# A change to a kernel

A Trainium2 kernel in raw Bass. Each change is traced through the code before it is run; then its result is given, and at the end why.

## The inputs

The reference program's inputs, by name, type and shape:

~~~text
L0_attn_x: float32 [1, 2048, 512]
L0_attn_ln1_g: float32 [512]
L0_attn_ln1_b: float32 [512]
L0_attn_ln2_g: float32 [512]
L0_attn_ln2_b: float32 [512]
L0_attn_tm_g: float32 [512]
L0_attn_tm_b: float32 [512]
L0_attn_time_decay: float32 [512]
L0_attn_time_first: float32 [512]
L0_attn_Wk: float32 [512, 512]
L0_attn_Wv: float32 [512, 512]
L0_attn_Wr: float32 [512, 512]
L0_attn_Wo: float32 [512, 512]
L0_attn_bo: float32 [512]
L0_attn_cm_g: float32 [512]
L0_attn_cm_b: float32 [512]
L0_attn_Wck: float32 [512, 2048]
L0_attn_Wcv: float32 [2048, 512]
L0_attn_Wcr: float32 [512, 512]
L0_ffn_gate_w: float32 [512, 32]
L0_ffn_e_bias: float32 [32]
L0_ffn_Wu: float32 [32, 512, 256]
L0_ffn_Wd: float32 [32, 256, 512]
L0_ffn_Wsu: float32 [512, 1024]
L0_ffn_Wsd: float32 [1024, 512]
~~~

## The kernel

This version passes the check below. Parts that the changes do not touch are left out, as marked.

~~~python
import concourse.bass as bass
from concourse import mybir
from contextlib import ExitStack
F = mybir.dt.float32
R = mybir.dt.float32r
HALF = mybir.dt.float16
I32 = mybir.dt.int32
U32 = mybir.dt.uint32
ALU = mybir.AluOpType
ACT = mybir.ActivationFunctionType
AX = mybir.AxisListType.X
P = 128
T, H = 2048, 512
NT = T // P
BT = 4
NB = NT // BT
# ... lines 17 to 20 left out
SI = 1024
NSI = SI // P
E, EI, TOPK, GROUPS = 32, 256, 4, 4
# ... lines 24 to 26 left out
GROUP = 12
# ... lines 28 to 35 left out
    def __init__(self, engine, sem, base=0):
        self.engine, self.sem, self.base, self.k = engine, sem, base, 0
# ... lines 38 to 45 left out
    engine.nop(nofuse=True)
def program(nc, a, out, scratch):
    ctx = ExitStack()
    sem_names = {}
    def sem(name):
        if name not in sem_names:
            sem_names[name] = ctx.enter_context(nc.semaphore(name))
        return sem_names[name]
    def at(name, shape, dt, kb):
        return nc.alloc_sbuf_tensor_at(name, shape, dt, offset=SBUF0 + int(kb * KB))
    with ctx:
# ... lines 57 to 65 left out
        ident = at("ident", [P, P], F, 200.5)
# ... lines 67 to 78 left out
        wck = [[at(f"wck_{s}{q}", [P, C, BLK], R, 32 * n + 8 * q) for q in range(4)] for n, s in enumerate(("hi", "lo"))]
        wcr = [at(f"wcr_{s}", [P, C, H], R, 64 + 8 * n) for n, s in enumerate(("hi", "lo"))]
# ... lines 81 to 92 left out
        mix = [[at(f"mix_{s}{n}", [P, C, BLK], R, kb) for s, kb in zip(("hi", "lo"), kbs)]
               for n, kbs in enumerate(((136, 144), (128, 172.5)))]
        wr = [at(f"wr_{s}", [P, C, H], R, kb) for s, kb in (("hi", 152.5), ("lo", 164.5))]
        wcv = [[at(f"wcv_{s}{n}", [P, C, H], R, kb) for s, kb in zip(("hi", "lo"), kbs)]
# ... lines 97 to 103 left out
        chain_f = at("chain_f", [P, 3, 12], F, 184)
        chain_i = at("chain_i", [P, 2, 12], I32, 184.25)
        tm_g, tm_b, decay, tf_g, om_g, tf_b, dsum, dwb, vm = (at(name, [P, C], F, 184.5 + n / 32) for n, name in enumerate(
            ("tm_g", "tm_b", "decay", "tf_g", "om_g", "tf_b", "dsum", "dwb", "vm")))
        r2 = at("r2", [P, NT], F, 184.8125)
        nm2 = at("nm2", [P, NT], F, 184.875)
        bns0, bns1 = (at(name, [P, 4, 6], F, 185 + n / 4) for n, name in enumerate(("bns0", "bns1")))
        bna0, bna1 = (at(name, [P, 4, 2], F, 185.125 + n / 4) for n, name in enumerate(("bna0", "bna1")))
        vring = at("vring", [P, 4, 2 * H], R, 80)
        g2b = at("g2b", [P, 4, H], F, 96)
        f1 = at("f1", [P, 2, BT, H], F, 104)
        f2 = at("f2", [P, BT, H], F, 120)
        hb = at("hb", [P, BT, H], F, 128)
        xcT = [at(f"xcT_{s}", [P, C, BLK + 1], R, 136 + 8.0625 * n) for n, s in enumerate(("hi", "lo"))]
        rc = at("rc", [P, BT, H], F, 152.5)
        ra = at("ra", [P, 2, BLK], F, 160.5)
        ksp = [at(f"ksp_{s}", [P, 2, BLK], R, 164.5 + 4 * n) for n, s in enumerate(("hi", "lo"))]
        hT = [at(f"hT_{c}", [P, 2, BLK], R, kb) for c, kb in enumerate((172.5, 176.5, 196, 186))]
        gw = [at(f"gw_{s}", [P, C, E], R, 180.5 + 0.5 * n) for n, s in enumerate(("hi", "lo"))]
        gwf = at("gwf", [P, C, E], F, 181.5)
        sgT = at("sgT", [E, BLK], F, 182)
        tmp = at("tmp", [P, BT, H], F, 186)
        scores = at("scores", [P, NT, E], F, 194)
        wsu = [at(f"wsu_{s}", [P, C, SI], R, 16 * n) for n, s in enumerate(("hi", "lo"))]
        wsd = [at(f"wsd_{s}", [P, NSI, H], R, 32 + 16 * n) for n, s in enumerate(("hi", "lo"))]
        hTb = at("hTb", [P, 2, 2, C, BLK], R, 64)
        so = at("so", [P, BT, H], F, 112)
        raw3 = [at("raw3a", [P, 2, C * 2 * P], F, 120), at("raw3b", [P, 2, C * 2 * P], F, 96)]
        big = [at(f"big{n}", [P, NT, E], F, kb) for n, kb in enumerate((186, 188, 190, 192, 196, 198))]
        cmp4 = at("cmp4", [P, E, E], F, 186)
        hot_p = at("hot_p", [P, 2, NT, P], HALF, 172.5)
        hot_q = at("hot_q", [P, 2, NT, SLOT_TILES], HALF, 152.5)
        iota_p = at("iota_p", [P, P], F, 180.5)
        iota_q = at("iota_q", [P, SLOT_TILES], F, 181)
        token = at("token", [P, NT], F, 181.375)
        four = at("four", [P, NT], F, 181.4375)
        before = at("before", [P, GROUPS, GROUPS], F, 181.5)
        top8 = at("top8", [P, NT, 8], F, 181.5625)
        ebias = at("ebias", [P, E], F, 182.0625)
        small = at("small", [P, 8, NT * GROUPS], F, 182.1875)
        smi = at("smi", [P, 2, NT * GROUPS], I32, 184.1875)
        slot_i = at("slot_i", [P, TOPK, NT], I32, 184.6875)
        share = at("share", [P, NT, E], F, 158.5)
        ends_i = at("ends_i", [P, E], I32, 185.1875)
        owner_i = at("owner_i", [P, SLOT_TILES], I32, 185.3125)
        passes_i = at("passes_i", [P, 2], I32, 185.6875)
        ids = at("ids", [P, SLOT_TILES], I32, 206.0)
        rows_i = at("rows_i", [P, SLOT_TILES], I32, 206.5)
        spare = at("spare", [P, SLOT_TILES], F, 207)
        hot_f = at("hot_f", [P, NT, SLOT_TILES], HALF, 96)
        wu4 = at("wu4", [P, 4, C * EI], F, 120)
        wd4 = at("wd4", [P, 4, EI // P * H], F, 136)
        XRING, YRING = 6, 4
        xg = [at(f"xg{n}", [P, H + E], F, 2.125 * n + (96 if n < 3 else 64)) for n in range(XRING)]
# ... lines 158 to 165 stand in the diff
        bank = [ctx.enter_context(nc.psum_tensor(f"bank{i}", [P, 512], F)) for i in range(8)]
        block = ctx.enter_context(nc.Block())
        RSQRT_STEPS = 3 + 9
        def rsqrt_of(dve, st, v, y, half, magic, t):
            st.do(nc.vector.tensor_scalar(half, v.bitcast(I32), 1, None, ALU.logical_shift_right))
            st.sync()
            st.do(nc.vector.tensor_scalar(magic, half, -1.0, float(0x5F3759DF), ALU.mult, ALU.add))
            st.sync()
            st.do(nc.vector.tensor_copy(y, magic.bitcast(F)))
            for _ in range(3):
                st.sync()
                st.do(nc.vector.scalar_tensor_tensor(out=t, in0=y, scalar=-0.5, in1=y, op0=ALU.mult, op1=ALU.mult))
                st.sync()
                st.do(nc.vector.tensor_tensor(t, t, v, ALU.mult))
                st.sync()
                st.do(nc.vector.scalar_tensor_tensor(out=y, in0=t, scalar=1.5, in1=y, op0=ALU.add, op1=ALU.mult))
            st.sync()
        def rsqrt(dve, st, v, y):
            rsqrt_of(dve, st, v, y, nsci[:, 0], nsci[:, 1], nsc[:, 15])
        STATS_STEPS = 2 * BT + 1
        def stats(dve, st, src, eps):
            for j in range(BT):
                st.do(nc.vector.bn_stats(bns[:, j], src[:, j]))
            st.sync(apart=True)
            for j in range(BT):
                st.do(nc.vector.bn_aggr(bna[:, j], bns[:, j]))
            st.sync()
            st.do(nc.vector.tensor_scalar(nsc[:, 1], bna[:, :, 1], eps, None, ALU.add))
            st.sync()
        SETS = ((0, 1), (2, 3, 4, 5), (6, 7, 8, 9), (10, 11, 12, 13), (14, 15))
        f1_flat = f1[:].rearrange("p a j d -> p (a j) d")
        def xt(t):
            return f1_flat[:, t] if t < 8 else xq[:, t - 8]
        def flat(m):
            return m[:].rearrange("p c n -> p (c n)")
        SPLITS = {"wr": wr, "wcr": wcr, **{f"wck{q}": [wck[0][q], wck[1][q]] for q in range(4)},
                  **{f"wcv{q}": wcv[q // 2] for q in range(4)}}
        SPLIT_ORDER = ("wr", "wcv0", "wck0", "wcr", "wcv1", "wcv2", "wck1", "wck2", "wck3", "wcv3")
        def split_count(name):
            return SPLIT_ORDER.index(name) + 1
        def raw_loaded(name):
            return ("wcv_raw", 16 * int(name[3]) + 16) if name.startswith("wcv") else (f"{name}_raw", 16)
        def act_hi(act, name):
            hi, lo = SPLITS[name]
            loaded, count = raw_loaded(name)
            act.wait_ge(sem(loaded), count)
            nc.scalar.activation(flat(hi), flat(raws[name]), ACT.Copy).then_inc(sem("whi"), 1)
        def dve_lo(dve, name):
            hi, lo = SPLITS[name]
            dve.wait_ge(sem("whi"), split_count(name))
            nc.vector.tensor_tensor(flat(lo), flat(raws[name]), flat(hi), ALU.subtract).then_inc(sem("wlo"), 1)
        def dve_params(dve, st):
            dve.wait_ge(sem("pt_in"), 16 * 4)
            st.do(nc.vector.tensor_tensor(tf_g[:], tf[:], tm_g[:], ALU.mult))
# ... lines 220 to 333 left out
        def act_mix_hi(act, b, c):
            hi, lo = mix[b % 2]
            act.wait_ge(sem("mix_in"), b * C + c + 1)
            nc.scalar.activation(hi[:, c], mx[b % 2][:, c], ACT.Copy).then_inc(sem("mixhi_in"), 1)
# ... lines 338 to 406 left out
        def stage1_gpsimd(pool):
# ... lines 408 to 411 left out
            nc.gpsimd.memset(ident[:], 0.0).then_inc(sem("cst"), 1)
# ... lines 413 to 415 left out
            nc.gpsimd.affine_select(out=ident[:], in_=ident[:], compare_op=ALU.not_equal, fill=1.0, base=0,
# ... lines 417 to 429 left out
        def pe_turn(pe, b, *chunks):
            for c in chunks:
                if b * C + c >= 2:
                    pe.wait_ge(sem("mix_in"), b * C + c - 1)
                for j in range(BT):
                    i = nc.tensor.transpose(bank[4 + c % 2][:, j * P:(j + 1) * P],
                                            xt(b * BT + j)[:, c * P:(c + 1) * P], ident[:])
                i.then_inc(sem("tr_in"), 1)
        def pe_gate(pe, b, *tiles):
            hilo = mix[b % 2]
            for j in tiles:
# ... lines 441 to 444 left out
                split_product(bank[6 + t % 2][:], lambda s, c: hilo[s][:, c, j * P:(j + 1) * P],
# ... lines 446 to 492 left out
        def split_product(dst, lhs, rhs, n):
            parts = [(0, 0), (0, 1), (1, 0)]
            for c in range(n):
                for k, (l, r) in enumerate(parts):
                    i = nc.tensor.matmul(dst, lhs(l, c), rhs(r, c), start=c == 0 and k == 0,
                                         stop=c == n - 1 and k == 2)
            return i
# ... lines 500 to 524 left out
        def stage1_sync(sp):
            for name, credit in (("u_in", 4), ("h_st", 16), ("kc_free", 2), ("klo_in", 2), ("vc_done", 2),
                                 ("loTH_in", 8), ("ht_st", 16),
                                 ("bs_st", 16), ("xt4", 2), ("u4", 2), ("r4", 2), ("at4", 2), ("al4", 2),
# ... lines 529 to 626 left out
        def dve_tail_a(dve, b):
            dve.wait_ge(sem("vc_done"), 2 + NCI * (b + 1))
# ... lines 629 to 649 left out
        def stage2_vector(dve, front):
# ... lines 651 to 667 left out
            with dve.Fori(1, NB - 1) as b:
# ... lines 669 to 682 left out
        def act_hi_xc(act, b, first=False):
# ... lines 684 to 686 left out
            else:
                for s in range(2):
                    nc.scalar.activation(xcT[s][:, :, 0:1], xcT[s][:, :, BLK:BLK + 1], ACT.Copy).then_inc(sem("carry2"), 1)
                act.wait_ge(sem("carry2"), 2 + 2 * b)
            for c in range(C):
                act.wait_ge(sem("trT_in"), b * C + c + 1)
                nc.scalar.activation(xcT[0][:, c, 1:BLK + 1], bank[6 + c % 2][:], ACT.Copy).then_inc(sem("hiT_in"), 1)
# ... lines 694 to 698 left out
        def act_inner(act, n, i, router=None):
            act.wait_ge(sem("kc_in"), n + 1)
            act.wait_ge(sem("klo_in"), n + 1)
            nc.scalar.activation(ra[:, i % 2], bank[4 + i % 2][:], ACT.Relu).then_inc(sem("kc_free"), 1)
            act.wait_ge(sem("kc_free"), n + 3)
            nc.scalar.activation(ra[:, i % 2], ra[:, i % 2], ACT.Square).then_inc(sem("sq"), 1)
            if router is not None:
                act_router_before(act, router, i)
            act.wait_ge(sem("sq"), n + 1)
            act.wait_ge(sem("vc_done"), n + 1)
            nc.scalar.activation(ksp[0][:, i % 2], ra[:, i % 2], ACT.Copy).then_inc(sem("khi_in"), 1)
        def act_hi_h(act, b, c):
            act.wait_ge(sem("trH_in"), b * C + c + 1)
            act.wait_ge(sem("ht_st"), 16 * C * b + 16)
            nc.scalar.activation(hT[c][:, 0], bank[6 + c % 2][:], ACT.Copy).then_inc(sem("hiTH_in"), 1)
# ... lines 714 to 720 left out
        def act_router_behind(act, b, i):
# ... lines 722 to 724 left out
            if i == TH_AT + 2:
                wait_apart(act, sem("tsc_in"), b + 1)
                nc.scalar.activation(scores[:, bass.ds(b * BT, BT)].rearrange("p j e -> p (j e)"), bank[6][:, 0:BT * E],
                                     ACT.Copy).then_inc(sem("sc_in"), 1)
        EARLY = {0: "wcv2", 1: "wck1", 2: "wck2", 3: "wck3", 5: "wcv3"}
        def act_block2(act, b, first=False, last=False):
# ... lines 731 to 740 left out
        def stage2_scalar(act):
            act.wait_ge(sem("gwf_in"), 16)
            nc.scalar.activation(gw[0][:], gwf[:], ACT.Copy).then_inc(sem("gwhi"), 1)
            act_block2(act, 0, first=True)
            act.wait_ge(sem("wst"), 32 * 4)
            with act.Fori(1, NB - 1) as b:
                act_block2(act, b)
            act_block2(act, NB - 1, last=True)
# ... lines 749 to 752 left out
        def stage2_gpsimd(pool):
            with pool.Fori(0, NB) as b:
                for i in range(NCI):
                    pool_inner(pool, b * NCI + i, i)
        def pe_inner_up(pe, n, i, weights, rhs):
            pe.wait_ge(sem("kc_free"), n + 1)
            split_product(bank[4 + i % 2][:], lambda s, c: weights[s][:, c, i * P:(i + 1) * P],
                          rhs, C).then_inc(sem("kc_in"), 1)
        def pe_inner_down(pe, n, i, last, rhs):
            pe.wait_ge(sem("klo_in"), n + 3)
            for j in range(BT):
                for k, (l, r) in enumerate(((0, 0), (0, 1), (1, 0))):
                    m = nc.tensor.matmul(bank[j][:], ksp[l][:, i % 2, j * P:(j + 1) * P], rhs(r),
                                         start=i == 0 and k == 0, stop=i == last and k == 2)
            m.then_inc(sem("vc_done"), 1)
# ... lines 768 to 774 left out
        def pe_turn_norm(pe, b, c):
            if c >= 2:
                pe.wait_ge(sem("loTH_in"), 8 + b * C + c - 1)
            for j in range(BT):
                m = nc.tensor.transpose(bank[6 + c % 2][:, j * P:(j + 1) * P], hb[:, j, c * P:(c + 1) * P], ident[:])
            m.then_inc(sem("trH_in"), 1)
        def pe_inner(pe, b, i, n, up, down, router, rc_done=None):
            if router and i == TH_AT + 2:
                pe.wait_ge(sem("sg_in"), b + 1)
            up(i)
            if router and i == TH_AT:
# ... lines 786 to 789 left out
            if router and i == TH_AT + 1:
                pe_logits(pe, b, 2)
                pe_logits(pe, b, 3)
            if i >= 2:
                down(i - 2)
            if router and i == TH_AT:
                pe.wait_ge(sem("kc_free"), n + 3)
# ... lines 797 to 800 left out
            if router and i == TH_AT + 2:
                pe_scores(pe, b)
        def pe_scores(pe, b):
            wait_apart(pe, sem("sg_in"), b + 1)
            for j in range(BT):
                m = nc.tensor.transpose(bank[6][:, j * E:(j + 1) * E], sgT[:, j * P:(j + 1) * P], ident[0:E, 0:E])
            m.then_inc(sem("tsc_in"), 1)
        def pe_turn_xc(pe, b, c):
# ... lines 809 to 814 left out
            for j in range(BT):
                m = nc.tensor.transpose(bank[6 + c % 2][:, j * P:(j + 1) * P], rows[:, j, c * P:(c + 1) * P], ident[:])
            m.then_inc(sem("trT_in"), 1)
        def pe_block2(pe, b, first=False, last=False):
            pe.wait_ge(sem("loT_in"), b * C + C)
            for j in range(BT):
                if j >= 2:
                    pe.wait_ge(sem("rc_in"), b * BT + j - 1)
                split_product(bank[6 + j % 2][:], lambda s, c: xcT[s][:, c, 1 + j * P:1 + (j + 1) * P],
                              lambda s, c: wcr[s][:, c], C).then_inc(sem("rcp_in"), 1)
            def down(i):
# ... lines 826 to 833 left out
            for i in range(NCI):
                pe_inner(pe, b - 1, i, b * NCI + i, up, down, not first, b * BT + BT)
            for i in (NCI - 2, NCI - 1):
                if not last:
# ... lines 838 to 840 left out
                down(i)
        def stage2_tensor(pe):
# ... lines 843 to 848 left out
            with pe.Fori(1, NB - 1) as b:
                pe_block2(pe, b)
            pe_block2(pe, NB - 1, last=True)
# ... lines 852 to 863 left out
        def sp_block2(sp, b, first=False, last=False):
            def ring(i):
                n = b * NCI + i
                if not (first and i < 4):
                    wait_apart(sp, sem("vc_done"), n - 1)
                if first and i % 4 == 0:
                    sp.wait_ge(sem("wst"), 32 * max(2, i // 4 + 1))
                sp.dma_start(vring[:, i % 4].bitcast(F), wcv_d[i]).then_inc(sem(f"vr_in{i % 4}"), 16)
            if not last:
                wait_apart(sp, sem("trT_in"), b * C + C)
                if first:
                    sp.wait_ge(sem("sum0_in"), BT)
                sp.dma_start(f2[:], z_rows[bass.ds(b + 1, 1)].rearrange("a p j d -> p (a j) d")).then_inc(sem("zl_in"), 16)
            for i in range(4):
                ring(i)
            if not first:
                sp_tail2(sp, b - 1)
                if not last:
                    wait_apart(sp, sem("xp_st"), 16 * b)
                    sp.dma_start(f1[:, bass.ds((b + 1) & 1, 1)].rearrange("p a j d -> p (a j) d"),
                                 x_rows[bass.ds(b + 1, 1)].rearrange("a p j d -> p (a j) d")).then_inc(sem("x2_in"), 16)
            if first:
                store_wcv(sp, 2)
            ring(4)
            if first:
                sp.wait_ge(sem("wst"), 32 * 3)
                sp_raw(sp, "wcv3", wcv_rows[3])
            if not first:
                sp_hT(sp, b - 1)
            for i in range(5, NCI):
                if first and i == 9:
                    store_wcv(sp, 3)
                ring(i)
        def stage2_sync(sp):
            gates_stored(sp)
            sp_block2(sp, 0, first=True)
            with sp.Fori(1, NB - 1) as b:
                sp_block2(sp, b)
            sp_block2(sp, NB - 1, last=True)
        N3 = NB * NCI
        BETWEEN_AT = 2
        def pe_block3(pe, b, router=False, between=None):
            pe.wait_ge(sem("hb_in"), 16 * b + 16)
            def down(i):
                if i == 0:
                    if b == 0:
                        pe.wait_ge(sem("u_in"), NB * BT + 4)
                    else:
                        pe.wait_ge(sem("sh_in"), b * BT)
                pe.wait_ge(sem(f"wsd_lo{i // 4}"), i % 4 // 2 + 1)
                pe_inner_down(pe, N3 + b * NSI + i, i, NSI - 1, lambda s: wsd[s][:, i])
            rhs = lambda s, c: hTb[:, bass.ds(b & 1, 1), s, c].rearrange("p a t -> p (a t)")
            def up(i):
                pe.wait_ge(sem(f"wsu_lo{i // 4}"), i % 4 // 2 + 1)
                pe_inner_up(pe, N3 + b * NSI + i, i, wsu, rhs)
            for i in range(NSI):
# ... lines 920 to 925 stand in the diff
            pe.wait_ge(sem("sel_in"), 1)
            sel = big[3][:].rearrange("p n e -> p (n e)")
            nc.tensor.matmul(bank[6][:], tri[:], sel, start=True, stop=True)
            nc.tensor.matmul(bank[7][:], onesq[:], sel, start=True, stop=True).then_inc(sem("cnt_in"), 1)
        def pe_ids(pe, choices):
            for k in choices:
                pe.wait_ge(sem("hot_in"), k + 1)
                for n in range(NT):
                    m = nc.tensor.matmul(bank[6][:, 0:SLOT_TILES], hot_p[:, k % 2, n], hot_q[:, k % 2, n],
                                         start=k == 0 and n == 0, stop=k == TOPK - 1 and n == NT - 1)
                m.then_inc(sem("ids_mm"), 1)
        def stage3_tensor(pe):
# ... lines 938 to 944 stand in the diff
                return wsu[m][:, :, 2 * k * P:2 * (k + 1) * P], raw3[k % 2][:, 0].rearrange("p (c n) -> p c n", c=C)
            return wsd[m][:, 2 * k:2 * k + 2], raw3[k % 2][:, 1].rearrange("p (c n) -> p c n", c=2)
        def act_hi3(act, *parts):
            for which, k in parts:
                act.wait_ge(sem(f"raw3_in{k % 2}"), 32 * (k // 2) + 32)
                act.wait_ge(sem("kc_in"), N3)
                dst, src = part3(0, which, k)
                nc.scalar.activation(dst, src, ACT.Copy).then_inc(sem("w3hi"), 1)
        def lo3(engine, ops, *parts):
            for which, k in parts:
# ... lines 955 to 961 stand in the diff
                    act_hi3(act, *((("u", 2),), (("d", 2), ("u", 3)), (("d", 3),))[i])
                if i == 3 and router:
# ... lines 964 to 978 stand in the diff
            nc.gpsimd.iota(iota_q[:], [[1, SLOT_TILES]], base=0, channel_multiplier=0, allow_small_or_imprecise_dtypes=True)
            nc.gpsimd.iota(token[:], [[P, NT]], base=1, channel_multiplier=1, allow_small_or_imprecise_dtypes=True)
            nc.gpsimd.iota(four[:], [[TOPK, NT]], base=0, channel_multiplier=0, allow_small_or_imprecise_dtypes=True)
            nc.gpsimd.iota(spare[:], [[0, SLOT_TILES // 2], [P, 2]], base=T + 1, channel_multiplier=1,
                           allow_small_or_imprecise_dtypes=True)
            nc.gpsimd.memset(before[:], 1.0).then_inc(sem("num_in"), 1)
            pool.wait_ge(sem("num_in"), 1)
            nc.gpsimd.affine_select(out=before[:], in_=before[:], compare_op=ALU.is_gt, fill=0.0, base=0,
                                    pattern=[[1, GROUPS], [-1, GROUPS]], channel_multiplier=0).then_inc(sem("num_in"), 1)
        def pool_block3(pool, b, first=False, last=False):
            for i in range(NSI):
                pool_inner(pool, N3 + b * NSI + i, i)
                if first and i < 4:
                    lo3(pool, nc.gpsimd, ORDER3[4 + i])
                if first and i == TH_AT + 2:
                    pool_numbers(pool)
            if last:
                first_gathers(pool)
        def stage3_gpsimd(pool):
            pool_block3(pool, 0, first=True)
            with pool.Fori(1, NB - 1) as b:
                pool_block3(pool, b)
            pool_block3(pool, NB - 1, last=True)
        def sp_raw3(sp, k):
            if k >= 2:
                sp.wait_ge(sem("wsu_lo0"), k - 1)
                sp.wait_ge(sem("wsd_lo0"), k - 1)
            sp.dma_start(raw3[k % 2][:, 0].rearrange("p (c n) -> p c n", c=C),
                         square("L0_ffn_Wsu")[:, :, 2 * k * P:2 * (k + 1) * P]).then_inc(sem(f"raw3_in{k % 2}"), 16)
            sp.dma_start(raw3[k % 2][:, 1].rearrange("p (c n) -> p c n", c=2),
                         square("L0_ffn_Wsd")[:, 2 * k:2 * k + 2]).then_inc(sem(f"raw3_in{k % 2}"), 16)
        def sp_hTb(sp, b):
            sp.dma_start(hTb[:, b % 2].bitcast(F), hT_d[b]).then_inc(sem("hb_in"), 16)
        wu_rows = a["L0_ffn_Wu"].rearrange("e (c p) i -> e p c i", p=P)
        wd_rows = a["L0_ffn_Wd"].rearrange("e (c p) i -> e p c i", p=P)
        def load(sp, e, s):
            sp.dma_start(wu4[:, s].rearrange("p (c n) -> p c n", c=C),
                         wu_rows[bass.ds(e, 1)].rearrange("a p c i -> p (a c) i")).then_inc(sem(f"w4_in{s}"), 16)
            sp.dma_start(wd4[:, s].rearrange("p (c n) -> p c n", n=H),
                         wd_rows[bass.ds(e, 1)].rearrange("a p c i -> p (a c) i")).then_inc(sem(f"w4_in{s}"), 16)
        def landed(sp, r, s):
            wait_apart(sp, sem(f"w4_in{s}"), 32 * r + 32)
            sp.sem_inc(sem("win"), 1)
        def first_experts(sp):
            sp.wait_ge(sem("wsu_lo1"), 2)
            sp.wait_ge(sem("wsd_lo1"), 2)
            sp.wait_ge(sem("lg_in"), NB)
            for s in range(4):
                load(sp, s, s)
        def stage3_sync(sp):
            sp.wait_ge(sem("trT_in"), NB * C)
            sp_raw3(sp, 0)
            sp_raw3(sp, 1)
# ... lines 1032 to 1037 left out
            sp.wait_ge(sem("vc_done"), 2 + N3)
# ... lines 1039 to 1043 left out
            for b in range(NB):
                if b + 2 < NB:
                    sp.wait_ge(sem("kc_in"), N3 + (b + 1) * NSI)
# ... lines 1047 to 1059 left out
                sp.wait_ge(sem("sh_in"), (b + 1) * BT)
                sp.dma_start(shx_rows[b], so[:]).then_inc(sem("bs_st"), 16)
        def routing_vector(dve):
# ... lines 1063 to 1167 left out
                shape_q = [P, NT, SLOT_TILES]
                run(v.tensor_tensor(hot_f[:], iota_q[:].unsqueeze(1).to_broadcast(shape_q),
                                    col(q).unsqueeze(2).to_broadcast(shape_q), ALU.is_equal))
                v.tensor_tensor(hot_q[:, k % 2], hot_f[:], token[:].unsqueeze(2).to_broadcast(shape_q),
                                ALU.mult).then_inc(sem("hot_in"), 1)
                dve.wait_ge(sem("hot_in"), k + 1)
            for m in range(SLOT_TILES // E):
                sh = [P, E, E]
                run(v.tensor_tensor(cmp4[:], ends.unsqueeze(1).to_broadcast(sh),
                                    iota_q[:, m * E:(m + 1) * E].unsqueeze(2).to_broadcast(sh), ALU.is_le))
                run(v.tensor_reduce(small[:, 3 + m // 2, (m % 2) * E:(m % 2) * E + E], cmp4[:], AX, ALU.add))
            owner = small[:, 3:5].rearrange("p a b -> p (a b)")[:, 0:SLOT_TILES]
            run(v.tensor_scalar(owner, owner, float(E - 1), None, ALU.min))
            single = small[:, 6:8].rearrange("p a b -> p (a b)")[:, 0:SLOT_TILES].bitcast(I32)
            shifted = smi[:].rearrange("p a b -> p (a b)")[:, 0:SLOT_TILES]
            run(v.tensor_copy(single, owner))
            run(v.tensor_copy(owner_i[:], owner))
            for k in range(1, PACK):
                n = SLOT_TILES - k
                run(v.tensor_scalar(shifted[:, 0:n], single[:, k:], OWNER_BITS * k, None, ALU.logical_shift_left))
                run(v.tensor_tensor(owner_i[:, 0:n], owner_i[:, 0:n], shifted[:, 0:n], ALU.bitwise_or))
            whole = small[:, 5, 0:1]
            run(v.tensor_copy(whole, ends_i[:, E - 1:E]))
            run(v.tensor_scalar(whole, whole, float(GROUP_MUL), float(-GROUP_MUL), ALU.mult, ALU.add))
            run(v.tensor_copy(passes_i[:, 1:2], whole))
            v.tensor_scalar(passes_i[:, 0:1], passes_i[:, 1:2], GROUP_SHIFT, None,
                            ALU.arith_shift_right).then_inc(sem("owner_in"), 1)
            dve.wait_ge(sem("ids_mm"), TOPK)
            v.tensor_scalar(ids[:], bank[6][:, 0:SLOT_TILES], -1.0, 0.0, ALU.add, ALU.max).then_inc(sem("ids_in"), 1)
            filled, row = (small[:, n:n + 2].rearrange("p a b -> p (a b)")[:, 0:SLOT_TILES] for n in (0, 2))
            run(v.tensor_copy(filled, bank[6][:, 0:SLOT_TILES]))
            run(v.scalar_tensor_tensor(out=row, in0=filled, scalar=0.0, in1=spare[:], op0=ALU.is_equal, op1=ALU.mult))
            run(v.scalar_tensor_tensor(out=row, in0=filled, scalar=-1.0, in1=row, op0=ALU.add, op1=ALU.add))
            v.tensor_copy(rows_i[:], row).then_inc(sem("rows_in"), 1)
        N4 = N3 + NB * NSI
        def passes_of(engine):
            return engine.value_load(passes_i[0:1, 0:1], min_val=E // GROUP - 1, max_val=PASSES - 1)
        PASSES = SLOT_TILES // GROUP
        def owners(engine, g, n=GROUP):
            for k in range(n):
                if k % PACK == 0:
                    word = engine.value_load(owner_i[0:1, bass.ds(g + k, 1)], min_val=0,
                                             max_val=(1 << OWNER_BITS * PACK) - 1)
                yield k, (word >> OWNER_BITS * (k % PACK)) & E - 1
        def owners_before(engine, g, n):
            for k in range(n):
                j = k % (PACK - 1)
                if j == 0:
                    word = engine.value_load(owner_i[0:1, bass.ds(g + k - 1, 1)], min_val=0,
                                             max_val=(1 << OWNER_BITS * PACK) - 1)
                yield k, (word >> OWNER_BITS * j) & E - 1, (word >> OWNER_BITS * (j + 1)) & E - 1
        def x_count(i, t):
            return 16 * (GROUP // XRING) * i + 16 * (t // XRING) + 16
        def first_owners(engine, n):
# ... lines 1222 to 1254 stand in the diff
                up(g, u, e)
# ... lines 1256 to 1268 stand in the diff
            rest = GROUP * passes
            last = rest + GROUP - 1
            for k, e in owners(pe, rest + 1, GROUP - 1):
                if k < GROUP - 2:
                    step(passes, 1 + k, (1 + k) % 2, e)
            up(last, 1, e)
            down(last - 1, 0)
            turn(last, 1)
            down(last, 1)
        def stage4_scalar(act):
# ... lines 1279 to 1293 stand in the diff
                nc.scalar.activation(wds[:, u, 0], slot_of(wd4, e), ACT.Copy).then_inc(sem("wh4"), 1)
            def take_y(i, t, u, e, first=False):
                g = GROUP * i + t
# ... lines 1297 to 1303 stand in the diff
                a_hi(g - 1, 1 - u)
                w_hi(g, u, e)
                relu(g, u)
# ... lines 1307 to 1313 stand in the diff
            w_hi(0, 0, early[0])
# ... lines 1315 to 1320 stand in the diff
                for k, before, e in owners_before(act, GROUP * i + YRING + 1, GROUP):
                    step(i, YRING + 1 + k, before, e)
            n = GROUP - YRING - 1
            for k, before, e in owners_before(act, GROUP * passes + YRING + 1, n):
                step(passes, YRING + 1 + k, before, e, more=k < n - 1)
            a_hi(GROUP * passes + GROUP - 1, 1)
            take_y(passes, GROUP - 1, 1, e)
        def stage4_vector(dve):
            def square4(g, u):
                dve.wait_ge(sem("r4"), g + 3)
# ... lines 1331 to 1337 stand in the diff
                nc.vector.tensor_tensor(wds[:, u, 1], slot_of(wd4, e), wds[:, u, 0], ALU.subtract).then_inc(sem("wl4"), 1)
            def step(g, u, e):
                a_lo(g - 1, 1 - u)
                square4(g, u)
                w_lo(g, u, e)
            dve.wait_ge(sem("owner_in"), 1)
            passes = passes_of(dve)
            w_lo(0, 0, first_owners(dve, 1)[0])
            square4(0, 0)
            with dve.Fori(0, PASSES - 1) as i, dve.If(i < passes):
                for k, e in owners(dve, GROUP * i + 1):
                    step(GROUP * i + 1 + k, (1 + k) % 2, e)
            rest = GROUP * passes
            last = rest + GROUP - 1
            for k, e in owners(dve, rest + 1, GROUP - 1):
                step(rest + 1 + k, (1 + k) % 2, e)
            a_lo(last, 1)
        HALF_PASS = GROUP // 2
        def gather(pool, t, col):
            pool.indirect_dma_start(out=xg[t % XRING][:], out_offset=None, in_=h_d,
                                    in_offset=bass.IndirectOffsetOnAxis(ap=idc[:, col:col + 1].bitcast(U32), axis=0)
                                    ).then_inc(sem(f"xg_in{t % XRING}"), 16)
        def first_gathers(pool):
            pool.wait_ge(sem("ids_in"), 1)
            nc.gpsimd.tensor_copy(idc[:, GROUP:GROUP + 4], ids[:, 0:4]).then_inc(sem("idc_in"), 1)
            nc.gpsimd.tensor_copy(idc[:, 0:HALF_PASS], ids[:, 4:4 + HALF_PASS]).then_inc(sem("idc_in"), 1)
            wait_apart(pool, sem("idc_in"), 2)
            pool.wait_ge(sem("h_st"), 16 * NB + 16)
            pool.wait_ge(sem("share_st"), 16)
            gather(pool, 0, GROUP)
            gather(pool, 1, GROUP + 1)
        def stage4_gpsimd(pool):
            def add_rows(i, k):
                g = GROUP * i + k
                wait_apart(pool, sem("y4"), g + 3)
                u = k % 2
                if not isinstance(g, int) or g > 1:
                    wait_apart(pool, sem(f"y_st{u}"), (g - u) * 8)
                pool.indirect_dma_start(out=(res_d, shx_d)[u], out_offset=bass.IndirectOffsetOnAxis(ap=idy[:, k:k + 1].bitcast(U32), axis=0),
                                        in_=yo[:, k % YRING], in_offset=None, compute_op=ALU.add).then_inc(sem(f"y_st{u}"), 16)
            def fetch(i, k):
                wait_apart(pool, sem("y4"), GROUP * i + k + 4 - XRING + 3)
                gather(pool, k + 4, k)
            def slab(tile, of, name, at, n, first, counted):
                nc.gpsimd.tensor_copy(tile[:, at:at + n], of[:, bass.ds(first, n)]).then_inc(sem(name), 1)
                wait_apart(pool, sem(name), counted)
            def second_half(i, n):
                for s in range(XRING):
                    wait_apart(pool, sem(f"xg_in{s}"), x_count(i, s))
                slab(idc, ids, "idc_in", HALF_PASS, n, GROUP * i + 4 + HALF_PASS, 2 * i + 3)
                slab(idy, rows_i, "idy_in", HALF_PASS, HALF_PASS, GROUP * i + HALF_PASS, 2 * i + 2)
            def next_first_half(i):
                for t in range(4, 4 + HALF_PASS):
                    wait_apart(pool, sem(f"xg_in{t % XRING}"), x_count(i, t))
# ... lines 1392 to 1402 left out
            pool.wait_ge(sem("rows_in"), 1)
            passes = passes_of(pool)
            slab(idy, rows_i, "idy_in", 0, HALF_PASS, 0, 1)
            pool.wait_ge(sem("vc_done"), 2 + N4)
# ... lines 1407 to 1412 left out
            with pool.Fori(1, PASSES - 1) as i, pool.If(i < passes):
# ... lines 1414 to 1420 left out
        def stage4_sync(sp):
            sp.wait_ge(sem("owner_in"), 1)
            with sp.Fori(1, E // 4) as r:
                for s in range(4):
                    end = sp.value_load(ends_i[0:1, bass.ds(4 * r + s - 4, 1)], min_val=1, max_val=SLOT_TILES)
                    wait_apart(sp, sem("d4"), end + 2)
                    load(sp, 4 * r + s, s)
                    landed(sp, r if s else r - 1, (s - 1) % 4)
            landed(sp, E // 4 - 1, 3)
        PARTS = 8
        part_rows = lambda m: m.rearrange("(p n r) d -> p n (r d)", p=P, n=PARTS)
        def stage5_sync(sp):
            passes = passes_of(sp)
            for u in range(2):
                wait_apart(sp, sem(f"y_st{u}"), 8 * GROUP * passes + 8 * GROUP)
            for n in range(PARTS):
                for to, rows in zip(last, (res_d, shx_d)):
                    sp.dma_start(to[:, n], part_rows(rows[0:T])[:, n]).then_inc(sem(f"last_in{n}"), 16)
        def stage5_vector(dve):
            for n in range(PARTS):
                dve.wait_ge(sem(f"last_in{n}"), 32)
                nc.vector.tensor_tensor(last[0][:, n], last[0][:, n], last[1][:, n], ALU.add).then_inc(sem("o5"), 1)
        def stage5_scalar(act):
            for n in range(PARTS):
                act.wait_ge(sem("o5"), n + 1)
                act.dma_start(part_rows(out[0])[:, n], last[0][:, n]).then_inc(sem("o_st"), 16)
            act.wait_ge(sem("o_st"), 16 * PARTS)
        @block.sync
        def _(sp):
            stage1_sync(sp)
            stage2_sync(sp)
            stage3_sync(sp)
            stage4_sync(sp)
            stage5_sync(sp)
        @block.gpsimd
        def _(pool):
            stage1_gpsimd(pool)
            stage2_gpsimd(pool)
            stage3_gpsimd(pool)
            stage4_gpsimd(pool)
        @block.scalar
        def _(act):
            stage1_scalar(act)
            stage2_scalar(act)
            stage3_scalar(act)
            stage4_scalar(act)
            stage5_scalar(act)
        @block.vector
        def _(dve):
            front = stage1_vector(dve)
            stage2_vector(dve, front)
            routing_vector(dve)
            stage4_vector(dve)
            stage5_vector(dve)
        @block.tensor
# ... lines 1476 to 1483 stand in the diff
    from concourse import mybir as _mybir
    from concourse.bass_utils import run_bass_kernel_spmd as _run
    nc = _bacc.Bacc("TRN2", target_bir_lowering=False, num_devices=1)
    arrays, args = {}, {}
    for name, value in inputs.items():
        v = _np.ascontiguousarray(value)
        arrays[f"in_{name}"] = v
        args[name] = nc.dram_tensor(f"in_{name}", v.shape, _mybir.dt.from_np(v.dtype), kind="ExternalInput").ap()
    out = nc.dram_tensor("out", (1, T, H), _mybir.dt.float32, kind="ExternalOutput").ap()
    program(nc, args, out, lambda name, shape: nc.dram_tensor(name, shape, F).ap())
    r = _run(nc, [arrays], core_ids=[0])
    return r.results[0]["out"]
~~~

## The check

Each version is built for the chip and then run in the instruction-level simulator with its race detector on. The run must end, and the outputs must be finite and agree with the reference within bounds. A version can fail by a data race, a semaphore race, a deadlock, NaN or inf, wrong values, a read of memory that it has not written, or a refusal by the build. The simulator fills memory that was never written with NaN and refuses most reads of bytes that still belong to an earlier tile.

## Change 1, to the kernel above

~~~diff
--- before.py
+++ after.py
@@ -158,8 +158,8 @@
         xT4 = at("xT4", [P, 2, C * P], F, 0)
         a4 = at("a4", [P, 2, EI], F, 8)
         aT4 = at("aT4", [P, 2, 2, EI], R, 10)
-        yo = at("yo", [P, YRING, H], F, 14)
-        wds = at("wds", [P, 2, 2, EI // P * H], R, 34)
+        yo = at("yo", [P, YRING, H], F, 77)
+        wds = at("wds", [P, 2, 2, EI // P * H], R, 14)
         idc = at("idc", [P, GROUP + 4], I32, 103.5)
         idy = at("idy", [P, GROUP], I32, 103.625)
         last = [at(f"last{n}", [P, 8, NT // 8 * H], F, kb) for n, kb in enumerate((104, 64))]
@@ -920,6 +920,8 @@
                 pe_inner(pe, NB - 1, i, N3 + b * NSI + i, up, down, router, NB * BT)
                 if i == BETWEEN_AT and between:
                     between(pe)
+            if b == NB - 1:
+                return down
             down(NSI - 2)
             down(NSI - 1)
         def pe_counts(pe):
@@ -938,7 +940,7 @@
             pe_block3(pe, 0, router=True)
             pe_block3(pe, 1, between=pe_counts)
             pe_block3(pe, 2, between=lambda pe: pe_ids(pe, (0, 1)))
-            pe_block3(pe, 3, between=lambda pe: pe_ids(pe, (2, 3)))
+            return pe_block3(pe, 3, between=lambda pe: pe_ids(pe, (2, 3)))
         ORDER3 = (("u", 0), ("u", 1), ("d", 0), ("d", 1), ("u", 2), ("d", 2), ("u", 3), ("d", 3))
         def part3(m, which, k):
             if which == "u":
@@ -955,7 +957,7 @@
                 engine.wait_ge(sem("w3hi"), ORDER3.index((which, k)) + 1)
                 hi, src = part3(0, which, k)
                 ops.tensor_tensor(part3(1, which, k)[0], src, hi, ALU.subtract).then_inc(sem(f"ws{which}_lo{k // 2}"), 1)
-        def act_block3(act, b, router=False):
+        def act_block3(act, b, router=False, last=False):
             for i in range(NSI):
                 act_inner(act, N3 + b * NSI + i, i, NB - 1 if router else None)
                 if router and i < 3:
@@ -964,15 +966,19 @@
                     act.wait_ge(sem("xp_st"), 16 * NB)
                 if router:
                     act_router_behind(act, NB - 1, i)
+            if not last:
+                act_rows3(act, b, router)
+        def act_rows3(act, b, router=False):
             act.wait_ge(sem("vc_done"), 2 + N3 + (b + 1) * NSI)
             act.wait_ge(sem("bs_st"), 16 * b + 16)
-            for j in range(BT):
+            for j in (2, 3, 0, 1):
                 nc.scalar.activation(so[:, j], bank[j][:], ACT.Copy).then_inc(sem("sh_in"), 1)
         def stage3_scalar(act):
             act_hi3(act, *ORDER3[:4])
             act_block3(act, 0, router=True)
-            with act.Fori(1, NB) as b:
+            with act.Fori(1, NB - 1) as b:
                 act_block3(act, b)
+            act_block3(act, NB - 1, last=True)
         def pool_numbers(pool):
             pool.wait_ge(sem("sc_in"), NB)
             nc.gpsimd.iota(iota_p[:], [[1, P]], base=0, channel_multiplier=0, allow_small_or_imprecise_dtypes=True)
@@ -1222,33 +1228,33 @@
             return [e for _, e in owners(engine, 0, n)]
         def slot_of(ring, e):
             return ring[:, bass.ds(e & 3, 1)].rearrange("p a n -> p (a n)")
-        def stage4_tensor(pe):
+        def stage4_tensor(pe, down3):
             def tin(i, t, u):
                 s = t % XRING
                 pe.wait_ge(sem(f"xg_in{s}"), x_count(i, t))
                 pe.wait_ge(sem("xt4"), GROUP * i + t + 1)
                 for c in range(C):
-                    m = nc.tensor.transpose(bank[u][:, c * P:(c + 1) * P], xg[s][:, c * P:(c + 1) * P], ident[:])
+                    m = nc.tensor.transpose(bank[6 + u][:, c * P:(c + 1) * P], xg[s][:, c * P:(c + 1) * P], ident[:])
                 m.then_inc(sem("t4"), 1)
             def up(g, u, e):
                 pe.wait_ge(sem("win"), e + 1)
                 pe.wait_ge(sem("xt4"), g + 3)
                 pe.wait_ge(sem("r4"), g + 1)
                 for c in range(C):
-                    m = nc.tensor.matmul(bank[2 + u][:, 0:EI], xT4[:, u, c * P:(c + 1) * P],
+                    m = nc.tensor.matmul(bank[4 + u][:, 0:EI], xT4[:, u, c * P:(c + 1) * P],
                                          slot_of(wu4[:, :, c * EI:(c + 1) * EI], e), start=c == 0, stop=c == C - 1)
                 m.then_inc(sem("u4"), 1)
             def turn(g, u):
                 pe.wait_ge(sem("s4"), g + 1)
                 pe.wait_ge(sem("al4"), g + 1)
                 for c in range(EI // P):
-                    m = nc.tensor.transpose(bank[4 + u][:, c * P:(c + 1) * P], a4[:, u, c * P:(c + 1) * P], ident[:])
+                    m = nc.tensor.transpose(bank[2 + u][:, c * P:(c + 1) * P], a4[:, u, c * P:(c + 1) * P], ident[:])
                 m.then_inc(sem("at4"), 1)
             def down(g, u):
                 pe.wait_ge(sem("al4"), g + 3)
                 pe.wait_ge(sem("wl4"), g + 1)
                 pe.wait_ge(sem("y4"), g + 1)
-                split_product(bank[6 + u][:], lambda s, c: aT4[:, u, s, c * P:(c + 1) * P],
+                split_product(bank[u][:], lambda s, c: aT4[:, u, s, c * P:(c + 1) * P],
                               lambda s, c: wds[:, u, s, c * H:(c + 1) * H], EI // P).then_inc(sem("d4"), 1)
             def step(i, t, u, e):
                 g = GROUP * i + t
@@ -1256,13 +1262,18 @@
                 tin(i, t + 1, 1 - u)
                 down(g - 1, 1 - u)
                 turn(g, u)
-            pe.wait_ge(sem("sh_in"), NB * BT)
             pe.wait_ge(sem("owner_in"), 1)
             passes = passes_of(pe)
+            pe.wait_ge(sem("rows_in"), 1)
             tin(0, 0, 0)
+            down3(NSI - 2)
+            pe.wait_ge(sem("kc_free"), N4 + 2)
             up(0, 0, first_owners(pe, 1)[0])
             tin(0, 1, 1)
+            down3(NSI - 1)
+            pe.wait_ge(sem("sh_in"), (NB - 1) * BT + 1)
             turn(0, 0)
+            pe.wait_ge(sem("sh_in"), NB * BT)
             with pe.Fori(0, PASSES - 1) as i, pe.If(i < passes):
                 for k, e in owners(pe, GROUP * i + 1):
                     step(i, 1 + k, (1 + k) % 2, e)
@@ -1279,15 +1290,15 @@
             def x_in(g, u):
                 act.wait_ge(sem("t4"), g + 1)
                 act.wait_ge(sem("u4"), g + 1)
-                nc.scalar.activation(xT4[:, u], bank[u][:], ACT.Copy).then_inc(sem("xt4"), 1)
+                nc.scalar.activation(xT4[:, u], bank[6 + u][:], ACT.Copy).then_inc(sem("xt4"), 1)
             def relu(g, u):
                 act.wait_ge(sem("u4"), g + 3)
                 act.wait_ge(sem("at4"), g + 1)
-                nc.scalar.activation(a4[:, u], bank[2 + u][:, 0:EI], ACT.Relu).then_inc(sem("r4"), 1)
+                nc.scalar.activation(a4[:, u], bank[4 + u][:, 0:EI], ACT.Relu).then_inc(sem("r4"), 1)
             def a_hi(g, u):
                 act.wait_ge(sem("at4"), g + 3)
                 act.wait_ge(sem("d4"), g + 1)
-                nc.scalar.activation(aT4[:, u, 0], bank[4 + u][:, 0:EI], ACT.Copy).then_inc(sem("ah4"), 1)
+                nc.scalar.activation(aT4[:, u, 0], bank[2 + u][:, 0:EI], ACT.Copy).then_inc(sem("ah4"), 1)
             def w_hi(g, u, e):
                 act.wait_ge(sem("d4"), g + 1)
                 wait_apart(act, sem("win"), e + 1)
@@ -1297,7 +1308,7 @@
                 act.wait_ge(sem("d4"), g + 3)
                 if not first:
                     act.wait_ge(sem(f"y_st{u}"), (g - u) * 8 - 8 * YRING + 16)
-                nc.scalar.activation(yo[:, t % YRING], bank[6 + u][:], ACT.Copy,
+                nc.scalar.activation(yo[:, t % YRING], bank[u][:], ACT.Copy,
                                      scale=xg[t % XRING][:, bass.ds(H + e, 1)]).then_inc(sem("y4"), 1)
             def step(i, t, before, e, more=True, first=False):
                 g, u = GROUP * i + t, t % 2
@@ -1307,7 +1318,6 @@
                 if more:
                     x_in(g + 1, 1 - u)
                 take_y(i, t - 1, 1 - u, before, first)
-            act.wait_ge(sem("vc_done"), 2 + N4)
             act.wait_ge(sem("owner_in"), 1)
             passes = passes_of(act)
             early = first_owners(act, YRING + 1)
@@ -1315,6 +1325,7 @@
             x_in(0, 0)
             relu(0, 0)
             x_in(1, 1)
+            act_rows3(act, NB - 1)
             for t in range(1, YRING + 1):
                 step(0, t, early[t - 1], early[t], first=True)
             with act.Fori(0, PASSES - 1) as i, act.If(i < passes):
@@ -1331,7 +1342,7 @@
                 nc.vector.tensor_tensor(a4[:, u], a4[:, u], a4[:, u], ALU.mult).then_inc(sem("s4"), 1)
             def a_lo(g, u):
                 dve.wait_ge(sem("ah4"), g + 1)
-                nc.vector.tensor_tensor(aT4[:, u, 1], bank[4 + u][:, 0:EI], aT4[:, u, 0],
+                nc.vector.tensor_tensor(aT4[:, u, 1], bank[2 + u][:, 0:EI], aT4[:, u, 0],
                                         ALU.subtract).then_inc(sem("al4"), 1)
             def w_lo(g, u, e):
                 dve.wait_ge(sem("wh4"), g + 1)
@@ -1476,8 +1487,8 @@
         def _(pe):
             stage1_tensor(pe)
             stage2_tensor(pe)
-            stage3_tensor(pe)
-            stage4_tensor(pe)
+            down3 = stage3_tensor(pe)
+            stage4_tensor(pe, down3)
 def kernel(**inputs):
     import numpy as _np
     import concourse.bacc as _bacc
~~~

### Trace

1. The diff, hunk by hunk.
 - Tiles: `yo` moves from 14 to 77 KiB (4 x 2 KiB, so 77..85). `wds` moves from 34 to 14 (2 x 2 x 4 KiB, so 14..30).
 - `pe_block3`: for b = 3 it returns `down` instead of running down(6) and down(7). `stage3_tensor` returns that closure.
 - `act_block3`: its tail becomes `act_rows3`, skipped for the last block. The copy order becomes j = 2, 3, 0, 1, and the loop is `Fori(1, NB - 1)` plus a static last block.
 - `stage4_tensor`: tin uses banks 6+u, up 4+u, turn 2+u, down 0+u. The prologue mixes in down3 with waits on `rows_in`, `kc_free` and `sh_in`.
 - `stage4_scalar` and `stage4_vector`: the same bank renames. The `vc_done` wait is gone, and `act_rows3(act, NB - 1)` comes after `x_in(1, 1)`.
 - Block bodies: `down3` is passed on.

2. Constants: NB = 4, BT = 4, NSI = 8, N4 = N3 + 32. `vc_done`, `kc_free` and `klo_in` start with credit 2.

3. Does `wds` at 14..30 hit live data? It covers the end of `wsu` hi (0..16) and most of `wsu` lo (16..32). The last readers are the `up` products, the last of them with n = N4-1. ACT writes `wds` first in `w_hi(0, 0, early[0])`, after its `act_inner` for n = N4-1 ran `act.wait_ge(sem("kc_in"), n + 1)`, that is kc_in >= N4. The increment sits on the last matmul of the last up, and the Trainium skill's TensorE page says matmuls complete in program order, so every up has finished. DVE writes the lo half only after `wh4`. Neighbours: `xT4` 0..8, `a4` 8..10, `aT4` 10..14, then `wds` 14..30. The delayed downs read `wsd` at 32..64, which the new `wds` misses; the old place at 34 would have hit it. Closed by `kc_in`.

4. Does `yo` at 77..85 hit anything? `xg5` is 74.625 + 2.125 = 76.75 at its end, below 77. `hTb` is 64..96, with block 3 in slot 1 (80..96) and block 2 in slot 0. All reads of it are in the ups, covered by the same kc_in >= N4 on ACT, the writer of `yo`. The new overlap is `last[1]`, 64..96. SP loads it only after `wait_apart(sp, sem(f"y_st{u}"), 8 * GROUP * passes + 8 * GROUP)` for both u, so every DMA reading `yo` is complete. Closed.

5. The returned closure: `down` keeps b = 3 from its own call. down(6) uses n = N4-2 and down(7) n = N4-1 with stop at i == NSI-1. The other three calls do not meet `if b == NB - 1` and run their downs. The accumulation in banks 0..3 stays open across tin into 6 and 7 and up into 4. A first matmul clears bits only in its own bank, so the partial sums survive.

6. First write to bank 6: `tin(0, 0, 0)`. The ids group accumulated there, and DVE reads it for `ids` and for `filled`. `rows_in` is incremented by a later DVE copy that depends, through synchronised `run` steps, on `filled`; PE now has `pe.wait_ge(sem("rows_in"), 1)` before tin. The `ids` read precedes them on DVE. Bank 7 held the counts; DVE's consumer is in left-out lines, but the owners and `hot_in` feeding the final ids derive from those counts, so they lie earlier on DVE. No bank conflict shows here.

7. First write to bank 4: `up(0, 0, ...)`. The Relu of n = N4-2 reads bank 4 and that of N4-1 reads bank 5. `kc_free` reaches N4+2 only with all Relus done, and the new wait asks exactly N4+2. This also covers `up(1, 1)` in bank 5. Can the count be reached? The last `act_inner` needs vc_done >= N4 for its `khi_in` copy. With down(5) run at i = 7, vc_done = 2 + N4 - 2 = N4. The value is met without the deferred downs.

8. First writes to banks 0..3 by stage 4: turn(0,0) goes to bank 2. After three blocks sh_in = 12; the wait is for 13, the first of the last block's copies, and the order `(2, 3, 0, 1)` makes that bank 2. While ACT reads 3, 0 and 1, PE touches bank 2 only. Next, sh_in >= 16 precedes the loop, whose first step writes bank 5, bank 6, bank 0 and bank 3. Had the order stayed 0..3, bank 2 would have been unread at 13; the change includes the matching order. SP waits for (b+1) x 4, which the order does not alter, and block b's down(0) still waits for b x 4.

9. Is there a cycle in the new prologue?
 - PE: owner_in and rows_in need ids_mm = 4, and `pe_ids` for (2, 3) ran at i = 2 of block 3. tin(0,0) needs xg_in0 = 16 and xt4 >= 1 (credit 2).
 - Pool: `first_gathers` follows pool_inner of i = 7 and waits for ids_in, h_st and share_st. It issues gathers 0 and 1, and none of these waits names vc_done 2 + N4.
 - down3(6) needs klo_in N4+1, down3(7) N4+2: Pool's own earlier work.
 - up(0,0) needs win >= e+1, xt4 >= 3, r4 >= 1. ACT gives xt4 = 3 through x_in(0,0), which needs t4 = 1.
 - ACT then does relu(0,0) with u4 = 3, and x_in(1,1) with t4 = 2 from tin(0,1), for which PE needs xg_in1 = 16 and xt4 >= 2.
 - PE does down3(7); vc_done becomes 2 + N4. ACT's `act_rows3` waits for that and bs_st >= 64 (credit 16 plus three stores). sh_in goes 13, PE turns, then 16.
 The order has no loop among the printed lines.

10. SP in that order: `win` for slot 0 and the `share` store must not stand behind SP's sh_in >= 16. The last statement of `stage3_sync` is the `so` store after that wait. `stage4_sync` first lands (0, 3), so landings (0, 0..2) lie in stage 3, before the final sh_in wait. The same holds for `share_st` if SP issues it, since stage 4 does not contain it. Lines 1047 to 1059 are left out; nothing printed places a wait on the final downs there. Tile 0 needs win >= 1 if expert 0 owns it; `min_val=1` on `ends_i` indicates that expert 0 has a tile.

11. Later gathers: Pool waits for vc_done 2 + N4 before its rest; PE needs xg2 only in the loop's `tin(i, t + 1, 1 - u)`, after down3(7). `so` (112..120) is now written late; `wu4` begins at 120 and `xg2` ends at 102.375, so nothing live overlaps. `ksp` at 164.5..172.5, still read by down3, meets no printed stage-4 destination.

12. Steady state, g = 13 (u = 1): tin on bank 7 waits xt4 >= 14, so x_in(11) has read it. up on bank 5 waits r4 >= 14, relu(11). turn on bank 3 waits al4 >= 14, so a_lo(11) is done, itself after a_hi via ah4. down on bank 1 waits y4 >= 14, take_y(11). Every reader was renamed alike: `bank[6 + u]` in x_in, `bank[4 + u]` in relu, `bank[2 + u]` in a_hi and a_lo, `bank[u]` in take_y.

13. Credit check on step 12: xt4 starts at 2, so 14 means 12 copies, g = 0..11. The others use the same credit form, as with al4 in `down`, which waits g+3. The last tile drains likewise: `down(last - 1, 0)`, `turn(last, 1)`, `down(last, 1)`.

14. Removed wait: ACT's vc_done >= 2 + N4 guarded `wds` over `wsd`, which no longer overlap. The PE wait on sh_in 16 is split as in step 8. No new semaphore has a second incrementer: sh_in is raised by ACT alone.

15. Weighing: the riskiest new access is turn(0,0) writing bank 2 while `act_rows3` still runs; `sh_in` 13 with bank 2 copied first closes it. Behind it is `wds` over `wsu`, closed by kc_in N4. The remaining doubt is SP's unseen lines in step 10. The forecast is a pass.

Verdict before the run: it passes the check (chance of passing: 87 in 100).

### Result

The version passed the check. It also gave the right result on a Trainium2 chip.

## Why change 1 passed

A near version failed with a data race:

~~~text
PsumBankConflict: PSUM bank conflict (core 0): Activation READ(bank2) and the earlier PE WRITE(bank2) both use PSUM bank 2, partitions 0-31, and nothing orders them: the earlier instruction is PE instruction #3124 and engine Activation is only synchronized with PE instructions through #3122.
Prior Instruction I-9159 :  PE Matmult out=[dt.float32@bank2_set+128:[[512, 128], [1, 128]]] in=[dt.float32@ident_49_set:[[128, 128], [1, 128]], dt.float32@a4_191_set+128:[[512, 128], [1, 128]]] start_tensor_calc=True stop_tensor_calc=True is_transpose=True tile_size=(128, 128) tile_position=(0, 0)  update:S[at4]++1
[cut]
~~~

From that version to this one:

~~~diff
--- before.py
+++ after.py
@@ -972,5 +972,5 @@
             act.wait_ge(sem("vc_done"), 2 + N3 + (b + 1) * NSI)
             act.wait_ge(sem("bs_st"), 16 * b + 16)
-            for j in range(BT):
+            for j in (2, 3, 0, 1):
                 nc.scalar.activation(so[:, j], bank[j][:], ACT.Copy).then_inc(sem("sh_in"), 1)
         def stage3_scalar(act):
@@ -1272,4 +1272,5 @@
             tin(0, 1, 1)
             down3(NSI - 1)
+            pe.wait_ge(sem("sh_in"), (NB - 1) * BT + 1)
             turn(0, 0)
             pe.wait_ge(sem("sh_in"), NB * BT)
~~~

The change is most exposed where stage 4 first reuses the banks that still hold the last shared-expert rows. `turn(0, 0)` transposes into `bank[2 + u]`, which is bank 2, while `act_rows3(act, NB - 1)` is copying banks 0 to 3 into `so`.

Two lines hold it together. `for j in (2, 3, 0, 1)` makes bank 2 the first copy. `pe.wait_ge(sem("sh_in"), (NB - 1) * BT + 1)` waits for 13: twelve increments from the first three blocks plus that first copy. ACT alone raises `sh_in` in the printed lines. The following wait for 16 keeps the loop off the other banks until all four copies are done.

The near version lacks both lines. Its message names a PE write to bank 2, a transpose of `a4` that increments `at4`, which is the instruction inside `turn`, and an unordered Activation read of bank 2. That reader is likely the `so` copy; the message does not print it. There `turn(0, 0)` preceded the only `sh_in` wait in `stage4_tensor`. The message states the rule: two engines on one PSUM bank and partitions need an order. The PSUM page agrees and says that colliding accesses raise an error and mostly return wrong data.

The trace in hindsight. The forecast was right, and step 8 decided it: it counts 12, 13 and 16 and ties the wait for 13 to the copy order.

Step 4 holds: `hTb` takes 32 KiB, so slot 1 begins at 80 and `yo` at 77..85 spans both slots, and the closing by `kc_in` covers both.

Step 3 is false in "`xT4` 0..8": `[P, 2, C * P]` floats with C = 4 are 4 KiB, so `xT4` ends at 4. The verdict does not turn on it, since `wds` begins at 14. Step 9 is false in that `owner_in` needs `ids_mm` = 4: DVE raises `owner_in` before `dve.wait_ge(sem("ids_mm"), TOPK)`, so only `rows_in` stands behind that wait. The absence of a cycle is unaffected.

Steps 6 and 10 rested on left-out lines: DVE's reader of bank 7, and SP's landings of the first experts and the `share` store. The pass settles both for the simulator, and the chip gave the right result.

To carry over. When the next stage's first PSUM writes are moved ahead of the previous stage's bank copies, match each first write to a copy count that frees its bank, and check that the copy order makes that count cover that bank.
